# A change to a kernel

A Trainium2 kernel in raw Bass. Each change is traced through the code before it is run; then its result is given, and at the end why.

## The inputs

From the reference program:

~~~python
kernel_name = 'mk_decoder_preln_d1_seqx_r4_d0e231'
~~~

The reference program's inputs, by name, type and shape:

~~~text
x: float32 [32, 256, 256]
ctx_1024: float32 [32, 256, 256]
L0_attn_wq: float32 [256, 256]
L0_attn_bq: float32 [256]
L0_attn_wk: float32 [256, 16]
L0_attn_bk: float32 [16]
L0_attn_wv: float32 [256, 16]
L0_attn_bv: float32 [16]
L0_attn_wo: float32 [256, 256]
L0_attn_bo: float32 [256]
L0_xattn_Wi: float32 [256, 256]
L0_xattn_bi: float32 [256]
L0_xattn_Wg: float32 [256, 256]
L0_xattn_bg: float32 [256]
L0_xattn_A: float32 [256, 256]
L0_xattn_Bm: float32 [256, 256]
L0_xattn_Wo: float32 [256, 256]
L0_xattn_bo: float32 [256]
L0_xattn_decay: float32 [1, 16, 1]
L0_ffn_weight_int8: int8 [256, 256]
L0_ffn_weight_scale: float32 [256, 1]
L0_ffn_bias: float32 [256]
~~~

## The kernel

This version passes the check below. Parts that the changes do not touch are left out, as marked.

~~~python
from contextlib import ExitStack
import concourse.bass as bass
from concourse import mybir
ALU = mybir.AluOpType
ACT = mybir.ActivationFunctionType
F32 = mybir.dt.float32
BF16 = mybir.dt.bfloat16
F16 = mybir.dt.float16
I8 = mybir.dt.int8
AX_X = mybir.AxisListType.X
AX_XY = mybir.AxisListType.XY
RMAX = bass.bass_isa.ReduceOp.max
P = 128
B = 32
S = 256
D = 256
H = 16
HD = D // H
KD = D // P
NTOK = B * S
LN_EPS = 1e-5
QUANT_EPS = 1e-5
ROUND = 1.5 * 2.0 ** 23
GATE_SCALE = 1024.0
LN, QKV, MAXES, MAXROW, SCORES, TAIL, GATE = range(7)
RING = 4
STEPS = 16
Q_PART = [0, 0, 0, 1, 1, 2]
K_PART = [0, 1, 2, 0, 1, 0]
MROW = HD * len(K_PART)
T_ORDER = [("xhat", QKV, 1, 0), ("max", MAXROW, 1, 0), ("xn2", GATE, 1, 0), ("attn", TAIL, 1, 0), ("v", QKV, 1, 0),
           ("ctx", TAIL, 1, 0)]
H_ORDER = [("pv", TAIL, 4, 3), ("heads", TAIL, 4, 3), ("pv", SCORES, 4, 0), ("heads", SCORES, 4, 0),
# ... lines 34 to 36 left out
class Slot:
    def __init__(self, g, j):
        self.g, self.j = g, j
    def c(self, stage):
        return self.j - stage
    def active(self, stage):
        return not isinstance(self.g, int) or 0 <= RING * self.g + self.c(stage) < B
    def batch(self, stage):
        return self.g * RING + self.c(stage)
    def ring(self, stage, n=RING):
        return self.c(stage) % n
    def count(self, stage, per, m):
        return self.g * (RING * per) + (per * self.c(stage) + m)
    def ring_count(self, stage, per, n=RING):
        return self.g * (RING // n * per) + per * (self.c(stage) // n + 1)
    def before(self):
        return Slot(self.g, self.j - 1)
def wait(eng, sem, value):
    if isinstance(value, int) and value <= 0:
        return
    eng.wait_ge(sem, value)
def slots(eng, body, weights=lambda: None, ahead=3):
    for g in range(2):
        for j in range(RING):
            if g == 0 and j == ahead:
                weights()
            body(Slot(g, j))
    with eng.Fori(2, B // RING) as g:
        for j in range(RING):
            body(Slot(g, j))
    for g in range(B // RING, B // RING + 2):
        for j in range(RING):
            body(Slot(g, j))
def chunks(eng, *parts):
    def work(n, i):
        for do, lag in parts:
            if not isinstance(n, int) or 0 <= 4 * n + i - lag < S // 8:
                do(n, i - lag)
    for n in range(2):
        for i in range(4):
            work(n, i)
    with eng.Fori(2, S // 32) as n:
        for i in range(4):
            work(n, i)
    for i in range(max(lag for _, lag in parts)):
        work(S // 32, i)
def bass_decoder_layer(nc, x, ctx_in, wq, bq, wk, bk, wv, bv, wo, bo, Wi, bi, Wg, bg, A, Bm, Wo, bo2, decay,
                       w8, wscale, bias, row_masks, out):
    with ExitStack() as st:
        def sb(name, shape, dt=F32):
            return st.enter_context(nc.sbuf_tensor(name, shape, dt))
        def psum(name, shape, dt=F32):
            return st.enter_context(nc.psum_tensor(name, shape, dt))
        def sem(name):
            return st.enter_context(nc.semaphore(name))
        q_dram = nc.dram_tensor("q_parts", (RING, 3, D, S), BF16).ap()
        x2_dram = nc.dram_tensor("x2_rows", (S, B, D), F32).ap()
        drive_dram = nc.dram_tensor("drive_rows", (S, B, D), F32).ap()
        ident = sb("ident", [P, P])
        identb = sb("identb", [P, P], BF16)
        wq_sb = sb("wq_sb", [P, KD, D])
        wkv_sb = sb("wkv_sb", [P, KD, P])
        wo_sb = sb("wo_sb", [P, KD, D])
        WiT = sb("WiT", [P, KD, D])
        WgT = sb("WgT", [P, KD, D])
        AT = sb("AT", [P, KD, D])
# ... lines 103 to 105 left out
        Apart = sb("Apart", [P, 3, KD, D], BF16)
        bq_c = sb("bq_c", [P, KD])
        kv_bias = sb("kv_bias", [P, 1])
        masks = sb("masks", [P, 4])
        bi_c = sb("bi_c", [P, KD])
        bg_c = sb("bg_c", [P, KD])
# ... lines 112 to 154 left out
        ln3 = sb("ln3", [P, 2, 8])
        amax = sb("amax", [P, NTOK // P])
        gm = sb("gm", [P, 4])
        srow = sb("srow", [P, D])
        dblk, xblk = cin[:, :, 0, :], xin[:, :, 0, :]
        state = xres
        gnow = attn[:, :, :].rearrange("p k (t b) -> p k t b", b=B)
# ... lines 162 to 165 left out
        bank = [psum(f"bank{i}", [P, 512]) for i in range(8)]
        mbank, sbank, pvbank, tbank = bank[0:2], bank[2:4], bank[4][:, 0:S], bank[5]
        hbank = bank[4][:, S:2 * S]
        dbank = bank[6:8]
        names = """qkv_loaded w_ready ident_set wkv_zero const_set setup_t setup_e
            x_raw ln1_stats ln1_moments ln1_eps ln1_rstd xhat_ready xhatT_ready
            q_biased q_high q_res q_mid q_low q_stored k_steps v_ready
            max_scores max_taken max_row scores_ready probs_ready pv_ready pv_copied sums_inv heads_ready
            attnT_ready bias_added x2_ready x2_biased x2_stored ln2_stats ln2_moments ln2_eps ln2_rstd xn2_ready
            csq_ready r_ready gated inp_ready th_ready gate_ready mixed drive_ready drive_stored kv_copied w8_cast
            a_scaled a_parts state_zero gates_ready drive_turned u_high u_full u_low step_summed state_ready rows_ready
            x3_ready ln3_stats ln3_moments ln3_eps ln3_rstd xn3_ready amax_ready x3_biased
            own_max all_max scale_ready scale_inv srow_ready
# ... lines 179 to 182 left out
        V = lambda n: sems[n]
        x_loaded = [sem(f"x_loaded{i}") for i in range(2)]
        res_loaded = [sem(f"res_loaded{i}") for i in range(2)]
        q_loaded = [sem(f"q_loaded{i}") for i in range(RING)]
        dblk_loaded = [sem(f"dblk_loaded{i}") for i in range(2)]
        xblk_loaded = [sem(f"xblk_loaded{i}") for i in range(2)]
        out_stored = [sem(f"out_stored{i}") for i in range(4)]
        max_loaded = [sem(f"max_loaded{i}") for i in range(RING)]
        EMPTIED = {"xhat": "xhatT_ready", "heads": "heads_ready", "ctx": "csq_ready", "attn": "attnT_ready",
# ... lines 192 to 194 left out
        EMPTIED_PER = {"q": 2, "gate": 2, "inp": 2}
        def bank_reader(order, s, i):
            for back in range(1, len(order) + 1):
                name, stage, uses, which = order[i - back]
                t = s if i >= back else s.before()
                if t.active(stage):
                    per = EMPTIED_PER.get(name, 1)
                    return V(EMPTIED[name]), t.count(stage, uses * per, (which + 1) * per)
            return V("const_set"), 3
        def bank_free(pe, order, s, i):
            at, value = bank_reader(order, s, i)
            wait(pe, at, value)
        block = st.enter_context(nc.Block())
        N_QKV = 1 + KD + 1 + 2 * KD + 2
        N_LOADS = 2 + 5 + 2 * KD + KD + 3 + 1
# ... lines 210 to 212 left out
        def state_of(q):
            at = B * (4 * (q % 2) + q % 8 // 2)
            return state[:, q // 8, :, at:at + B]
        def wait_alone(eng, *waits):
            waits = [(at, value if isinstance(value, int) else eng.compute_val(value)) for at, value in waits]
            eng.wait_ge(V("const_set"), 3)
            for at, value in waits:
                wait(eng, at, value)
        @block.gpsimd
        def _(pl):
            pl.memset(ident[:, :], 0.0).then_inc(V("ident_set"), 1)
            pl.memset(wkv_sb[:, :, :], 0.0).then_inc(V("wkv_zero"), 1)
            pl.memset(kv_bias[:, :], 0.0).then_inc(V("wkv_zero"), 1)
            pl.wait_ge(V("ident_set"), 1)
            pl.affine_select(out=ident[:, :], in_=ident[:, :], compare_op=ALU.not_equal, fill=1.0, base=0,
                             pattern=[[-1, P]], channel_multiplier=1).then_inc(V("ident_set"), 1)
            pl.memset(power[:, :], -0.5).then_inc(V("const_set"), 1)
            pl.memset(vst[:, :, :, :], 1.0).then_inc(V("const_set"), 1)
            pl.wait_ge(V("ident_set"), 2)
            pl.tensor_copy(identb[:, :], ident[:, :]).then_inc(V("const_set"), 1)
            pl.wait_ge(V("const_set"), 3)
            def body(s):
                if s.active(TAIL):
                    if isinstance(s.g, int) and s.batch(TAIL) == 0:
                        pl.wait_ge(V("w_ready"), 16 * N_LOADS)
                    i = s.ring(TAIL, 2)
                    pl.wait_ge(res_loaded[i], s.ring_count(TAIL, 32, 2))
                    for k in range(KD):
                        ins = pl.tensor_tensor(xres[:, i, k, :], xres[:, i, k, :], bo_row[:, :], ALU.add)
                    ins.then_inc(V("bias_added"), 1)
                if s.active(QKV):
                    pl.wait_ge(V("q_high"), s.count(QKV, 1, 1))
                    pl.tensor_tensor(qres[:, :, :], qf[:, :, :], qpart[:, 0], ALU.subtract).then_inc(V("q_res"), 1)
                    pl.wait_ge(V("q_mid"), s.count(QKV, 1, 1))
                    pl.wait_ge(V("q_res"), s.count(QKV, 1, 1))
                    pl.tensor_tensor(qpart[:, 2], qres[:, :, :], qpart[:, 1], ALU.subtract).then_inc(V("q_low"), 1)
                for stage, t, n in ((TAIL, ln2, "ln2"), (LN, ln1, "ln1")):
                    if s.active(stage):
                        wait_alone(pl, (V(n + "_moments"), s.count(stage, 1, 1)))
                        pl.tensor_scalar(t[:, :, 7], t[:, :, 7], LN_EPS, None, ALU.add).then_inc(V(n + "_eps"), 1)
                        pl.wait_ge(V(n + "_eps"), s.count(stage, 1, 1))
                        pl.tensor_tensor(t[:, :, 7], t[:, :, 7], power[:, :], ALU.pow).then_inc(V(n + "_rstd"), 1)
                if s.active(TAIL):
                    pl.wait_ge(V("xn2_ready"), s.count(TAIL, 1, 1))
                    for k in range(KD):
                        ins = pl.tensor_tensor(xres[:, i, k, :], xres[:, i, k, :], bo2_row[:, :], ALU.add)
                    ins.then_inc(V("x2_biased"), 1)
            slots(pl, body)
            def rstd(n, c):
                i = c % 2
                wait_alone(pl, (V("ln3_moments"), n * 4 + (c + 1)))
                pl.tensor_scalar(ln3[:, i, 7:8], ln3[:, i, 7:8], LN_EPS, None, ALU.add).then_inc(V("ln3_eps"), 1)
                pl.wait_ge(V("ln3_eps"), n * 4 + (c + 1))
                pl.tensor_tensor(ln3[:, i, 7:8], ln3[:, i, 7:8], power[:, 0:1], ALU.pow).then_inc(V("ln3_rstd"), 1)
            def add_bias(n, c):
                pl.wait_ge(V("xn3_ready"), n * 4 + (c + 1))
                row = x3[:, bass.ds(n * 4 + c, 1), :].rearrange("p a d -> p (a d)")
                pl.tensor_tensor(row, row, bias_row[:, :], ALU.add).then_inc(V("x3_biased"), 1)
            def step16(n):
                for c in range(4):
                    if not (isinstance(n, int) and 4 * n + c < 3):
                        rstd(n, c - 3)
                        add_bias(n, c - 3)
            step16(0)
            with pl.Fori(1, S // 16) as n:
                step16(n)
            rstd(S // 16, -3)
            add_bias(S // 16, -3)
            for c in (-2, -1):
                rstd(S // 16, c)
            for c in (-2, -1):
                add_bias(S // 16, c)
            pl.wait_ge(V("own_max"), 1)
            pl.partition_all_reduce(gm[:, 1:2], gm[:, 0:1], P, RMAX).then_inc(V("all_max"), 1)
            def add_residual(n, i):
                pl.wait_ge(V("ff_rescaled"), n * 4 + (i + 1))
                pl.tensor_tensor(yout[i % 4], yout[i % 4], x3[:, bass.ds(n * 8 + 2 * i, 2), :], ALU.add)\
                  .then_inc(V("out_ready"), 1)
            chunks(pl, (add_residual, 0))
        @block.sync
        def _(sp):
            def load(dst, src):
                sp.dma_start(dst, src).then_inc(V("qkv_loaded"), 16)
            load(wq_sb[:, :, :], wq.rearrange("(k p) n -> p k n", p=P))
            for k in range(KD):
                load(bq_c[:, k:k + 1], bq[k * P:(k + 1) * P].rearrange("(p a) -> p a", a=1))
            load(masks[:, :], row_masks)
            def load_later(dst, src):
                sp.dma_start(dst, src).then_inc(V("w_ready"), 16)
            def load_weights():
                for (dst, _, _), src in zip(turned, (Wi, Wg, A, Bm, Wo)):
                    load_later(dst, src.rearrange("(k p) n -> p k n", p=P))
                for dst, src in ((wo_sb, wo), (w8_raw, w8)):
                    load_later(dst[:, :, :], src.rearrange("(k p) n -> p k n", p=P))
                for dst, src in ((bi_c, bi), (bg_c, bg)):
                    for k in range(KD):
                        load_later(dst[:, k:k + 1], src[k * P:(k + 1) * P].rearrange("(p a) -> p a", a=1))
                for k in range(KD):
                    load_later(decay_c[:, k:k + 1], decay[0, 8 * k:8 * k + 8, :].rearrange("h (a b) -> h a b", a=1).broadcast_to((8, HD, 1)))
                for dst, src in ((bo_row, bo), (bo2_row, bo2), (bias_row, bias)):
                    load_later(dst[:, :], src.rearrange("(a n) -> a n", a=1).broadcast_to((P, D)))
                load_later(scale_row[:, :], wscale.rearrange("n a -> a n").broadcast_to((P, D)))
            def rows(t, s, stage):
                return t[bass.ds(s.batch(stage), 1), :, :].rearrange("a (k p) d -> p (a k) d", p=P)
            def time_rows(t, s, stage):
                return t[:, bass.ds(s.batch(stage), 1), :].rearrange("(k p) a d -> p (k a) d", p=P)
            def body(s):
                if s.active(LN):
                    i = s.ring(LN, 2)
                    wait(sp, V("xhat_ready"), s.count(LN, 1, -1))
                    sp.dma_start(xin[:, i], rows(x, s, LN)).then_inc(x_loaded[i], 16)
                if s.active(SCORES):
                    i = s.ring(SCORES, 2)
                    wait_alone(sp, (V("x2_stored"), s.count(SCORES, 16, -16)), (V("t_ctx"), s.count(SCORES, 1, -1)))
                    sp.dma_start(xres[:, i], rows(x, s, SCORES)).then_inc(res_loaded[i], 16)
                    sp.dma_start(cin[:, i], rows(ctx_in, s, SCORES)).then_inc(res_loaded[i], 16)
                if s.active(MAXROW):
                    r = s.ring(MAXROW)
                    sp.wait_ge(V("max_row"), s.count(MAXROW, 1, 1))
                    for k in range(KD):
                        sp.dma_start(qx[MROW:MROW + 1, r, :, k * P:(k + 1) * P], mneg[H * k:H * (k + 1), :])\
                          .then_inc(max_loaded[r], 16)
                if s.active(QKV):
                    r = s.ring(QKV)
                    wait_alone(sp, (V("q_low"), s.count(QKV, 1, 1)), (q_loaded[r], s.ring_count(QKV, 96) - 96))
                    sp.dma_start(q_dram[r].rearrange("a (m p) q -> p (a m) q", p=P),
                                 qpart[:, :, :, :].rearrange("p a m q -> p (a m) q")).then_inc(V("q_stored"), 16)
                    wait_alone(sp, (V("q_stored"), s.count(QKV, 16, 16)),
                               (V("scores_ready"), s.count(QKV, STEPS, -3 * STEPS)))
                    for i, part in enumerate(Q_PART):
                        sp.dma_start(qx[HD * i:HD * (i + 1), r],
                                     q_dram[r, part].rearrange("(h d) q -> d h q", d=HD)).then_inc(q_loaded[r], 16)
                if s.active(TAIL):
                    sp.wait_ge(V("x2_biased"), s.count(TAIL, 1, 1))
                    sp.dma_start(time_rows(x2_dram, s, TAIL), xres[:, s.ring(TAIL, 2)]).then_inc(V("x2_stored"), 16)
                if s.active(GATE):
                    sp.wait_ge(V("drive_ready"), s.count(GATE, 1, 1))
                    sp.dma_start(time_rows(drive_dram, s, GATE), drive[:, :, :]).then_inc(V("drive_stored"), 16)
# ... lines 351 to 353 left out
            def load_drive(n, c):
                wait(sp, V("drive_turned"), n * 4 + (c - 1))
                sp.dma_start(dblk[:, c % 2], drive_dram[bass.ds(n * 16 + 4 * c, 4), :, :].rearrange("t b d -> (t b) d"))\
                  .then_inc(dblk_loaded[c % 2], 16)
            def load_residual(n, c):
                wait(sp, V("x3_ready"), n * 4 + (c - 1))
                eight = x2_dram[bass.ds(n * 16 + 8 * (c // 2), 8), :, :].rearrange("(t two) b d -> two t b d", two=2)
                sp.dma_start(xblk[:, c % 2], eight[c % 2]).then_inc(xblk_loaded[c % 2], 16)
            def step16(n):
                for c in range(4):
                    load_drive(n, c)
                    if not (isinstance(n, int) and 4 * n + c < 2):
                        load_residual(n, c - 2)
            step16(0)
            with sp.Fori(1, S // 16) as n:
                step16(n)
            for c in (-2, -1):
                load_residual(S // 16, c)
            def store(n, i):
                sp.wait_ge(V("out_ready"), n * 4 + (i + 1))
                sp.dma_start(out[:, bass.ds(n * 32 + 8 * i, 8), :].rearrange("b (t two) d -> t b (two d)", two=2),
                             yout[i % 4].rearrange("p two d -> p (two d)")).then_inc(out_stored[i % 4], 16)
            chunks(sp, (store, 0))
            for i in range(4):
                sp.wait_ge(out_stored[i], 16 * (S // 32))
        @block.tensor
        def _(pe):
            pe.wait_ge(V("qkv_loaded"), 16 * N_QKV)
            pe.wait_ge(V("const_set"), 3)
            def turn_weights():
                pe.wait_ge(V("w_ready"), 16 * N_LOADS)
                for n, (src, dst, _) in enumerate(turned):
                    if dst is W8T:
                        pe.wait_ge(V("w8_cast"), 1)
                    wait(pe, V("setup_e"), n - 1)
                    for k in range(KD):
                        for m in range(KD):
                            ins = pe.transpose(sbank[n % 2][:, k * D + m * P:k * D + (m + 1) * P],
                                               src[:, m, k * P:(k + 1) * P], ident[:, :])
                    ins.then_inc(V("setup_t"), 1)
                pe.wait_ge(V("setup_e"), len(turned))
            def turn4(src, signal):
                for k in range(KD):
                    for m in range(KD):
                        ins = pe.transpose(tbank[:, k * S + m * P:k * S + (m + 1) * P], src[:, m, k * P:(k + 1) * P],
                                           ident[:, :])
                ins.then_inc(signal, 1)
            def dense(dst, w, act, signal):
                for m in range(KD):
                    for k in range(KD):
                        ins = pe.matmul(dst[:, m * S:(m + 1) * S], w[:, k, m * P:(m + 1) * P], act[:, k, :],
                                        start=(k == 0), stop=(k == KD - 1))
                ins.then_inc(signal, 1)
            def weigh(s, stage, k4, i):
                r = s.ring(stage)
                pe.wait_ge(V("probs_ready"), s.count(stage, STEPS, 4 * k4 + 4))
                if k4 == 0:
                    pe.wait_ge(V("v_ready"), s.count(stage, 1, 1))
                bank_free(pe, H_ORDER, s, i)
                for kt in range(KD):
                    for j in range(4):
                        ins = pe.matmul(pvbank[32 * j:32 * (j + 1), :], vst[:, r, kt, :], prob[:, k4 % 2, kt, j, :],
                                        start=(kt == 0), stop=(kt == KD - 1), skip_group_check=True)
                ins.then_inc(V("pv_ready"), 1)
            def turn_heads(s, stage, k4, i):
                pe.wait_ge(V("pv_copied"), s.count(stage, 4, k4 + 1))
                bank_free(pe, H_ORDER, s, i)
                for m in range(KD):
                    ins = pe.transpose(hbank[:, m * P:(m + 1) * P], pvs[:, m * P:(m + 1) * P], ident[:, :])
                ins.then_inc(V("t_heads"), 1)
            def body(s):
                for step in range(STEPS):
                    if s.active(SCORES):
# ... lines 427 to 432 left out
                        pe.matmul(sbank[step % 2][:, :], kb[0:MROW + 1, r, kt * P:(kt + 1) * P], qx[0:MROW + 1, r, h:h + 2, :],
                                  start=True, stop=True).then_inc(V("scores_ready"), 1)
                    if s.active(MAXES):
                        r = s.ring(MAXES)
# ... lines 437 to 439 left out
                        wait(pe, V("max_taken"), s.count(MAXES, STEPS, step - 1))
                        m, h = step // 8, 2 * (step % 8)
                        for e in range(2):
                            ins = pe.matmul(mbank[step % 2][:, e * S:(e + 1) * S], qx[0:MROW, r, h + e, m * P:(m + 1) * P],
                                            ka[0:MROW, r, :], start=True, stop=True)
                        ins.then_inc(V("max_scores"), 1)
                    if step == 0 and s.active(QKV):
                        pe.wait_ge(V("xhat_ready"), s.count(QKV, 1, 1))
                        bank_free(pe, T_ORDER, s, 0)
                        turn4(xhat, V("t_xhat"))
                    if step == 1 and s.active(TAIL):
                        weigh(s, TAIL, 3, 0)
                    if step == 2:
                        if s.active(QKV):
                            pe.wait_ge(V("xhatT_ready"), s.count(QKV, 1, 1))
                            bank_free(pe, D0_ORDER, s, 0)
                            dense(dbank[0], wq_sb, xhatT, V("d_q"))
                        if s.active(MAXROW):
                            pe.wait_ge(V("max_taken"), s.count(MAXROW, STEPS, STEPS))
                            bank_free(pe, T_ORDER, s, 1)
                            pe.transpose(tbank[0:32, 0:P], mx[:, s.ring(MAXROW, 2), :], ident[:, :]).then_inc(V("t_max"), 1)
                    if step == 3:
                        if s.active(TAIL):
                            turn_heads(s, TAIL, 3, 1)
                        if s.active(GATE):
                            pe.wait_ge(V("xn2_ready"), s.count(GATE, 1, 1))
                            bank_free(pe, T_ORDER, s, 2)
                            turn4(xn2, V("t_xn2"))
                    if step == 4 and s.active(QKV):
# ... lines 469 to 495 left out
                    if step == 8 and s.active(QKV):
                        wait_alone(pe, (V("kv_copied"), s.count(QKV, 1, 1)), bank_reader(T_ORDER, s, 4))
                        for m in range(KD):
                            ins = pe.transpose(tbank[:, m * HD:(m + 1) * HD], kf[MROW:MROW + HD, 0, m * P:(m + 1) * P],
                                               ident[MROW:MROW + HD, MROW:MROW + HD])
                        ins.then_inc(V("t_v"), 1)
                    if step == 9 and s.active(SCORES):
# ... lines 503 to 516 left out
                    if step in (12, 14) and s.active(GATE):
# ... lines 518 to 522 left out
                        for m in range(KD):
                            for k in range(KD):
                                ins = pe.matmul(dbank[1][:, m * D:(m + 1) * D], act[:, k, m * P:(m + 1) * P],
                                                w[:, k, :], start=(act is inp and m == 0 and k == 0),
                                                stop=(act is mix and k == KD - 1), skip_group_check=True)
                        if act is mix:
                            ins.then_inc(V("d_drive"), 1)
                    if step == 15 and s.active(SCORES):
                        turn_heads(s, SCORES, 2, 7)
            slots(pe, body, turn_weights)
            pe.wait_ge(V("a_parts"), 3)
            pe.wait_ge(V("drive_ready"), B)
            def rows_quarter(n, c, part):
                half, k = part // 2, part % 2
                if part == 0:
                    wait(pe, V("x3_ready"), n * 4 + (c - 1))
                    pe.wait_ge(V("state_ready"), n * 16 + 8 * (c // 2 + 1))
                ins = pe.matmul(sbank[c % 2][:, half * P:(half + 1) * P], state[:, c % 4 // 2, k, c % 2 * P:(c % 2 + 1) * P],
                                WoT[:, k, half * P:(half + 1) * P], start=(k == 0), stop=(k == KD - 1))
                if part == 3:
                    ins.then_inc(V("rows_ready"), 1)
            def step16(n):
                for q in range(16):
                    i, q4 = q // 4, q % 4
                    acc = mbank[i % 2][:, 0:KD * P].rearrange("p (m t b) -> p m t b", m=KD, b=B)[:, :, q4, :]
                    if q4 == 0:
                        pe.wait_ge(dblk_loaded[i % 2], n * 32 + 16 * (i // 2 + 1))
                        wait(pe, V("state_ready"), n * 16 + (4 * i - 4))
                        for m in range(KD):
                            ins = pe.matmul(mbank[i % 2][:, m * P:(m + 1) * P], dblk[:, i % 2, m * P:(m + 1) * P],
                                            ident[:, :], start=(m == 0), stop=False, is_transpose=True,
                                            skip_group_check=True)
                        ins.then_inc(V("drive_turned"), 1)
                    if not (isinstance(n, int) and 4 * n + i < 2):
                        rows_quarter(n, i - 2, q4)
                    pe.wait_ge(V("u_high"), n * 16 + (q + 1))
                    for rhs, ws in ((uh, 3), (ul, 2)):
                        for k in range(KD):
                            if rhs is ul:
                                pe.wait_ge(V("u_low"), n * 32 + (2 * q + k + 1))
                            for w in range(ws):
                                for m in range(KD):
                                    ins = pe.matmul(acc[:, m], Apart[:, w, k, m * P:(m + 1) * P], rhs[:, q % 2, k, :],
                                                    start=False, stop=(rhs is ul and k == KD - 1 and w == ws - 1),
                                                    skip_group_check=True)
                    ins.then_inc(V("step_summed"), 1)
            step16(0)
            with pe.Fori(1, S // 16) as n:
                step16(n)
            for c in (-2, -1):
                for part in range(4):
                    rows_quarter(S // 16, c, part)
            def turn(n, i):
                pe.wait_ge(V("ff_rounded"), n * 4 + (i + 1))
                wait(pe, V("ff_copied"), n * 4 + (i - 3))
                tb = bank[4 + i % 4][:, 0:256].bitcast(BF16).rearrange("p (k b q) -> p k b q", k=KD, b=2)
                for k in range(KD):
                    for blk in range(2):
                        ins = pe.transpose(tb[:, k, blk, :], quant[i % 4][:, k, blk, :], identb[:, :])
                ins.then_inc(V("ff_turned"), 1)
            def product(n, i):
                pe.wait_ge(V("ff_copied"), n * 4 + (i + 1))
                wait(pe, V("ff_rescaled"), n * 4 + (i - 3))
                for blk in range(2):
                    for k in range(KD):
                        ins = pe.matmul(bank[i % 4][:, blk * D:(blk + 1) * D], quantT[i % 4][:, k, blk, :], W8T[:, k, :],
                                        start=(k == 0), stop=(k == KD - 1))
                ins.then_inc(V("ff_summed"), 1)
            chunks(pe, (product, 2), (turn, 0))
        @block.scalar
        def _(act):
            def copy(dst, src, signal, func=ACT.Copy, **kw):
                act.activation(dst, src, func, **kw).then_inc(V(signal), 1)
            def load(dst, src):
                act.dma_start(dst, src).then_inc(V("qkv_loaded"), 16)
            act.wait_ge(V("wkv_zero"), 2)
            for k in range(KD):
                load(wkv_sb[:, k, MROW:MROW + HD], wv[k * P:(k + 1) * P, :])
                load(wkv_sb[:, k, 0:MROW].rearrange("p (g n) -> p g n", g=6),
                     wk[k * P:(k + 1) * P, :].rearrange("p (a n) -> p a n", a=1).broadcast_to((P, 6, HD)))
            load(kv_bias[MROW:MROW + HD, :], bv.rearrange("(p a) -> p a", a=1))
            load(kv_bias[0:MROW, :], bk.rearrange("(a p b) -> a p b", a=1, b=1).broadcast_to((6, HD, 1)))
            act.wait_ge(V("qkv_loaded"), 16 * N_QKV)
            act.wait_ge(V("const_set"), 3)
            def turned_weights():
                act.wait_ge(V("w_ready"), 16 * N_LOADS)
                copy(turned[-1][0], w8_raw[:, :, :].bitcast(I8), "w8_cast")
                copy(bg_c[:, :], bg_c[:, :], "bg_halved", scale=0.5)
                for n, (_, dst, scale) in enumerate(turned):
                    act.wait_ge(V("setup_t"), n + 1)
                    copy(dst[:, :, :].rearrange("p k n -> p (k n)"), sbank[n % 2][:, :], "setup_e", scale=scale)
                act.wait_ge(V("bg_halved"), 1)
            def pv_copy(s, stage, k4):
                act.wait_ge(V("pv_ready"), s.count(stage, 4, k4 + 1))
                wait(act, V("t_heads"), s.count(stage, 4, k4))
                copy(pvs[:, :], pvbank, "pv_copied")
            def body(s):
                for step in range(STEPS):
# ... lines 621 to 627 left out
                             scale=1.0 / D ** 0.5)
                    if step == 1 and s.active(QKV):
                        act.wait_ge(V("t_xhat"), s.count(QKV, 1, 1))
                        wait(act, V("d_kv"), s.count(QKV, 1, 0))
                        copy(xhatT[:, :, :].rearrange("p k q -> p (k q)"), tbank[:, :], "xhatT_ready")
                    if step == 2:
                        if s.active(TAIL):
                            pv_copy(s, TAIL, 3)
                        if s.active(MAXROW):
                            act.wait_ge(V("t_max"), s.count(MAXROW, 1, 1))
                            if s.before().active(MAXROW):
                                wait(act, max_loaded[s.before().ring(MAXROW)], s.before().ring_count(MAXROW, 32))
                            copy(mneg[:, :], tbank[0:32, 0:P], "max_row", scale=-1.0)
                    if step == 3 and s.active(QKV):
                        act.wait_ge(V("d_q"), s.count(QKV, 1, 1))
                        wait(act, V("q_res"), s.count(QKV, 1, 0))
                        for m in range(KD):
                            copy(qf[:, m, :], dbank[0][:, m * S:(m + 1) * S], "q_biased", ACT.Identity, bias=bq_c[:, m:m + 1])
                    if step == 4 and s.active(QKV):
                        act.wait_ge(V("q_biased"), s.count(QKV, 2, 2))
                        wait(act, V("q_stored"), s.count(QKV, 16, 0))
                        copy(qpart[:, 0], qf[:, :, :], "q_high")
                    if step == 5 and s.active(QKV):
                        act.wait_ge(V("d_kv"), s.count(QKV, 1, 1))
                        wait(act, V("t_v"), s.count(QKV, 1, 0))
                        wait(act, V("k_steps"), s.count(QKV, 6, 0))
                        copy(kf[:, 0, :], dbank[1][:, 0:S], "kv_copied", ACT.Identity, bias=kv_bias[:, 0:1])
                    if step == 6:
                        if s.active(SCORES):
# ... lines 657 to 692 left out
            def gates(n, i):
                wait(act, V("u_full"), n * 32 + (8 * i - 8))
                at = 4 * (i % 2)
                copy(gnow[:, :, at:at + 4, :], gate[:, :, bass.ds(n * 16 + 4 * i, 4), :], "gates_ready")
            def step16(n, last=False):
                for q in range(16):
                    i, q4 = q // 4, q % 4
                    if q % 8 == 0:
                        wait(act, V("rows_ready"), n * 4 + (i - 2))
                    act.wait_ge(V("step_summed"), n * 16 + (q + 1))
                    copy(state_of(q),
                         mbank[i % 2][:, 0:KD * P].rearrange("p (m t b) -> p m t b", m=KD, b=B)[:, :, q4, :],
                         "state_ready", ACT.Tanh)
                    if q4 == 1 and i < 3:
                        gates(n, i + 1)
                    if q4 == 1 and i == 3 and not last:
                        gates(n + 1, 0)
            gates(0, 0)
            step16(0)
            with act.Fori(1, S // 16 - 1) as n:
                step16(n)
            step16(S // 16 - 1, last=True)
            act.wait_ge(V("scale_inv"), 1)
            def divide(n, i):
                wait(act, V("ff_rounded"), n * 4 + (i - 3))
                act.activation(scaled[i % 4].rearrange("p k (t b) -> p k t b", b=B),
                               gate[:, :, bass.ds(n * 32 + 8 * i, 8), :], ACT.Copy,
                               scale=gm[:, 3:4]).then_inc(V("ff_scaled"), 1)
            def turned_out(n, i):
                act.wait_ge(V("ff_turned"), n * 4 + (i + 1))
                wait(act, V("ff_summed"), n * 4 + (i - 3))
                copy(quantT[i % 4].rearrange("p k b q -> p (k b q)"), bank[4 + i % 4][:, 0:256].bitcast(BF16), "ff_copied")
            chunks(act, (divide, 0), (turned_out, 2))
        @block.vector
        def _(dve):
            dve.wait_ge(V("qkv_loaded"), 16 * N_QKV)
            def heads_sums(s, stage, k4):
                dve.wait_ge(V("t_heads"), s.count(stage, 4, k4 + 1))
                t = hbank[:, 0:KD * P].rearrange("p (m j n) -> p m j n", m=KD, j=4)
                dve.reciprocal(rsum[:, :, :], t[:, :, :, HD]).then_inc(V("sums_inv"), 1)
            def heads_scaled(s, stage, k4):
                dve.wait_ge(V("sums_inv"), s.count(stage, 4, k4 + 1))
                t = hbank[:, 0:KD * P].rearrange("p (m j n) -> p m j n", m=KD, j=4)
                if k4 == 0:
                    wait(dve, V("t_attn"), s.count(stage, 1, 0))
                for m in range(KD):
                    ins = dve.tensor_tensor(attn[:, m, 64 * k4:64 * (k4 + 1)].rearrange("p (j n) -> p j n", j=4),
                                            t[:, m, :, 0:HD],
                                            rsum[:, m, :].rearrange("p (j a) -> p j a", a=1).broadcast_to((P, 4, HD)), ALU.mult)
                ins.then_inc(V("heads_ready"), 1)
            def stats(src, t, n):
                for m in range(KD):
                    ins = dve.bn_stats(t[:, m, 0:6], src[:, m, :])
                ins.then_inc(V(n + "_stats"), 1)
            def moments(s, stage, t, n):
                wait_alone(dve, (V(n + "_stats"), s.count(stage, 1, 1)))
                for m in range(KD):
                    ins = dve.bn_aggr(t[:, m, 6:8], t[:, m, 0:6])
                ins.then_inc(V(n + "_moments"), 1)
            def norm(s, stage, src, t, dst, n, ready):
                dve.wait_ge(V(n + "_rstd"), s.count(stage, 1, 1))
                for m in range(KD):
                    ins = dve.tensor_scalar(dst[:, m, :], src[:, m, :], t[:, m, 6:7], t[:, m, 7:8], ALU.subtract, ALU.mult)
                ins.then_inc(V(ready), 1)
            def k_step(s, n):
                r = s.ring(QKV)
                if n == 0:
                    dve.wait_ge(V("kv_copied"), s.count(QKV, 1, 1))
                    dve.tensor_scalar(kf[:, 1, :], kf[:, 0, :], masks[:, 0:1], None, ALU.mult).then_inc(V("k_steps"), 1)
                    return
                dve.wait_ge(V("k_steps"), s.count(QKV, 6, n))
                if n == 1 or n == 3:
                    ins = dve.tensor_copy(kh[:, n // 2, :], kf[:, 1 + n // 2, :])
                if n == 2:
                    ins = dve.scalar_tensor_tensor(out=kf[:, 2, :], in0=kh[:, 0, :], scalar=masks[:, 1:2], in1=kf[:, 1, :],
                                                   op0=ALU.mult, op1=ALU.add)
                if n == 4:
                    wait(dve, V("max_scores"), s.count(QKV, STEPS, -3 * STEPS))
                    ins = dve.scalar_tensor_tensor(out=ka[:, r, :], in0=kh[:, 1, :], scalar=masks[:, 2:3], in1=kf[:, 2, :],
                                                   op0=ALU.mult, op1=ALU.add)
                if n == 5:
                    wait(dve, V("scores_ready"), s.count(QKV, STEPS, -3 * STEPS))
                    ins = dve.tensor_scalar(kb[:, r, :], ka[:, r, :], masks[:, 3:4], None, ALU.add)
                ins.then_inc(V("k_steps"), 1)
            def body(s):
                tail, x2 = s.active(TAIL), xres[:, s.ring(TAIL, 2)]
                for step in range(STEPS):
                    if s.active(MAXES):
# ... lines 781 to 784 left out
                        dve.tensor_reduce(mx[:, s.ring(MAXES, 2), H * m + h:H * m + h + 2],
                                          mbank[step % 2][:, :].rearrange("p (e q) -> p e q", e=2), AX_X, ALU.max)\
                           .then_inc(V("max_taken"), 1)
                    stage, k4 = {3: (TAIL, 3), 7: (SCORES, 0), 11: (SCORES, 1), 15: (SCORES, 2)}.get(step, (None, None))
                    heads = k4 is not None and s.active(stage)
                    if heads:
                        heads_sums(s, stage, k4)
# ... lines 792 to 839 left out
                    if step == 15 and s.active(GATE):
                        dve.tensor_scalar(gate[:, :, :, bass.ds(s.batch(GATE), 1)].rearrange("p k q a -> p k (q a)"),
                                          th[:, :, :], 0.5 * GATE_SCALE, 0.5 * GATE_SCALE, ALU.mult, ALU.add)\
                           .then_inc(V("gate_ready"), 1)
# ... lines 844 to 858 left out
            dve.wait_ge(V("state_zero"), 1)
            def row_work(n, c, piece):
                i = c % 2
                done = n * 4 + (c + 1)
                row = x3[:, bass.ds(n * 4 + c, 1), :].rearrange("p a d -> p (a d)")
                xn3 = gate[:, :, bass.ds(n * 16 + 4 * c, 4), :]
                if piece == 0:
                    dve.wait_ge(V("rows_ready"), done)
                    dve.wait_ge(xblk_loaded[i], n * 32 + 16 * (c // 2 + 1))
                    dve.tensor_tensor(row, sbank[i][:, 0:D], xblk[:, i], ALU.add).then_inc(V("x3_ready"), 1)
                if piece == 1:
                    wait_alone(dve, (V("x3_ready"), done))
                    dve.bn_stats(ln3[:, i, 0:6], row).then_inc(V("ln3_stats"), 1)
                    wait_alone(dve, (V("ln3_stats"), done))
                    dve.bn_aggr(ln3[:, i, 6:8], ln3[:, i, 0:6]).then_inc(V("ln3_moments"), 1)
                if piece == 2:
                    dve.wait_ge(V("ln3_rstd"), done)
                    dve.tensor_scalar(xn3, row.rearrange("p (k t b) -> p k t b", k=KD, b=B), ln3[:, i, 6:7], ln3[:, i, 7:8],
                                      ALU.subtract, ALU.mult).then_inc(V("xn3_ready"), 1)
                if piece == 3:
                    dve.wait_ge(V("xn3_ready"), done)
                    dve.tensor_reduce(amax[:, bass.ds(n * 4 + c, 1)], xn3, mybir.AxisListType.XYZ, ALU.max,
                                      apply_absolute_value=True).then_inc(V("amax_ready"), 1)
            def step16(n):
                for q in range(16):
                    i, j = q // 4, q % 2
                    last = state_of((q - 1) % 16)
                    summed, *halves = (v if isinstance(n, int) else dve.compute_val(v)
                                       for v in (n * 16 + q, n * 32 + (2 * q + 1), n * 32 + (2 * q + 2)))
                    if q % 4 == 0:
                        dve.wait_ge(V("gates_ready"), n * 4 + (i + 1))
                    g = gnow[:, :, q % 8, :]
                    wait(dve, V("state_ready"), summed)
                    dve.tensor_tensor(uh[:, j], g, last, ALU.mult).then_inc(V("u_high"), 1)
                    for k in range(KD):
                        dve.tensor_tensor(u[:, j, k], g[:, k], last[:, k], ALU.mult).then_inc(V("u_full"), 1)
                    for k in range(KD):
                        dve.wait_ge(V("u_full"), halves[k])
                        dve.tensor_tensor(ul[:, j, k], u[:, j, k], uh[:, j, k], ALU.subtract).then_inc(V("u_low"), 1)
                    if not (isinstance(n, int) and 4 * n + i < 3):
                        row_work(n, i - 3, q % 4)
            step16(0)
            with dve.Fori(1, S // 16) as n:
                step16(n)
            for piece in range(4):
                row_work(S // 16, -3, piece)
            for piece in range(4):
                for c in (-2, -1):
                    row_work(S // 16, c, piece)
            dve.wait_ge(V("amax_ready"), NTOK // P)
            dve.tensor_reduce(gm[:, 0:1], amax[:, :], AX_X, ALU.max).then_inc(V("own_max"), 1)
            dve.wait_ge(V("all_max"), 1)
            dve.tensor_scalar(gm[:, 2:3], gm[:, 1:2], 1.0 / 127.0, QUANT_EPS, ALU.mult, ALU.max).then_inc(V("scale_ready"), 1)
            dve.wait_ge(V("scale_ready"), 1)
            dve.reciprocal(gm[:, 3:4], gm[:, 2:3]).then_inc(V("scale_inv"), 1)
            dve.tensor_scalar(srow[:, :], scale_row[:, :], gm[:, 2:3], None, ALU.mult).then_inc(V("srow_ready"), 1)
            dve.wait_ge(V("srow_ready"), 1)
            dve.wait_ge(V("x3_biased"), NTOK // P)
            def clip(n, i):
                done = n * 4 + (i + 1)
                dve.wait_ge(V("ff_scaled"), done)
                dve.tensor_scalar(scaled[i % 4], scaled[i % 4], 127.0, -128.0, ALU.min, ALU.max)\
                   .then_inc(V("ff_clipped"), 1)
            def rescale(n, i):
                dve.wait_ge(V("ff_summed"), n * 4 + (i + 1))
                wait(dve, out_stored[i % 4], 16 * (n + i // 4))
                dve.tensor_tensor(yout[i % 4], bank[i % 4][:, :].rearrange("p (b d) -> p b d", b=2),
                                  srow[:, :].rearrange("p (a d) -> p a d", a=1).broadcast_to((P, 2, D)), ALU.mult)\
                   .then_inc(V("ff_rescaled"), 1)
            def to_integer(n, i):
                done = n * 4 + (i + 1)
                dve.wait_ge(V("ff_clipped"), done)
                wait(dve, V("ff_turned"), done - 4)
                dve.tensor_scalar(quant[i % 4].rearrange("p k b q -> p k (b q)"), scaled[i % 4], ROUND, -ROUND,
                                  ALU.add, ALU.add).then_inc(V("ff_rounded"), 1)
            chunks(dve, (clip, 0), (rescale, 4), (to_integer, 0))
_INS = ["x", "ctx_1024", "L0_attn_wq", "L0_attn_bq", "L0_attn_wk", "L0_attn_bk", "L0_attn_wv", "L0_attn_bv",
# ... lines 936 to 938 left out
def kernel(**inputs):
    import numpy as _np
    import concourse.bacc as _bacc
    from concourse import mybir as _mybir
    from concourse.bass_utils import run_bass_kernel_spmd as _run
    nc = _bacc.Bacc("TRN2", target_bir_lowering=False, num_devices=1)
    arrays, args = {}, []
    row_masks = _np.zeros((P, 4), _np.float32)
    for i, part in enumerate(K_PART):
        at = slice(HD * i, HD * (i + 1))
        row_masks[at, 0] = 1.0
        row_masks[at, 1] = -1.0 if part >= 1 else 0.0
        row_masks[at, 2] = -1.0 if part >= 2 else 0.0
    row_masks[MROW, 3] = 1.0
    for name, a in [(n, inputs[n]) for n in _INS] + [("row_masks", row_masks)]:
        a = _np.ascontiguousarray(a)
# ... lines 955 to 957 left out
        args.append(nc.dram_tensor(f"in_{name}_dram", a.shape, _mybir.dt.from_np(a.dtype), kind="ExternalInput").ap())
    args.append(nc.dram_tensor("out_0_dram", (B, S, D), F32, kind="ExternalOutput").ap())
    bass_decoder_layer(nc, *args)
    r = _run(nc, [arrays], core_ids=[0])
    return r.results[0]["out_0_dram"]
~~~

## The check

Each version is built for the chip and then run in the instruction-level simulator with its race detector on. The run must end, and the outputs must be finite and agree with the reference within bounds. A version can fail by a data race, a semaphore race, a deadlock, NaN or inf, wrong values, a read of memory that it has not written, or a refusal by the build. The simulator fills memory that was never written with NaN and refuses most reads of bytes that still belong to an earlier tile.

## Change 1, to the kernel above

~~~diff
--- before.py
+++ after.py
@@ -49,6 +49,8 @@
         return self.g * (RING * per) + (per * self.c(stage) + m)
     def ring_count(self, stage, per, n=RING):
         return self.g * (RING // n * per) + per * (self.c(stage) // n + 1)
+    def first(self, stage):
+        return isinstance(self.g, int) and self.batch(stage) == 0
     def before(self):
         return Slot(self.g, self.j - 1)
 def wait(eng, sem, value):
@@ -233,7 +235,7 @@
             pl.wait_ge(V("const_set"), 3)
             def body(s):
                 if s.active(TAIL):
-                    if isinstance(s.g, int) and s.batch(TAIL) == 0:
+                    if s.first(TAIL):
                         pl.wait_ge(V("w_ready"), 16 * N_LOADS)
                     i = s.ring(TAIL, 2)
                     pl.wait_ge(res_loaded[i], s.ring_count(TAIL, 32, 2))
@@ -276,12 +278,9 @@
             step16(0)
             with pl.Fori(1, S // 16) as n:
                 step16(n)
-            rstd(S // 16, -3)
-            add_bias(S // 16, -3)
-            for c in (-2, -1):
-                rstd(S // 16, c)
-            for c in (-2, -1):
-                add_bias(S // 16, c)
+            for work in (rstd, add_bias):
+                for c in (-3, -2, -1):
+                    work(S // 16, c)
             pl.wait_ge(V("own_max"), 1)
             pl.partition_all_reduce(gm[:, 1:2], gm[:, 0:1], P, RMAX).then_inc(V("all_max"), 1)
             def add_residual(n, i):
@@ -293,13 +292,13 @@
         def _(sp):
             def load(dst, src):
                 sp.dma_start(dst, src).then_inc(V("qkv_loaded"), 16)
-            load(wq_sb[:, :, :], wq.rearrange("(k p) n -> p k n", p=P))
-            for k in range(KD):
-                load(bq_c[:, k:k + 1], bq[k * P:(k + 1) * P].rearrange("(p a) -> p a", a=1))
-            load(masks[:, :], row_masks)
             def load_later(dst, src):
                 sp.dma_start(dst, src).then_inc(V("w_ready"), 16)
             def load_weights():
+                load(wq_sb[:, :, :], wq.rearrange("(k p) n -> p k n", p=P))
+                for k in range(KD):
+                    load(bq_c[:, k:k + 1], bq[k * P:(k + 1) * P].rearrange("(p a) -> p a", a=1))
+                load(masks[:, :], row_masks)
                 for (dst, _, _), src in zip(turned, (Wi, Wg, A, Bm, Wo)):
                     load_later(dst, src.rearrange("(k p) n -> p k n", p=P))
                 for dst, src in ((wo_sb, wo), (w8_raw, w8)):
@@ -378,7 +377,6 @@
                 sp.wait_ge(out_stored[i], 16 * (S // 32))
         @block.tensor
         def _(pe):
-            pe.wait_ge(V("qkv_loaded"), 16 * N_QKV)
             pe.wait_ge(V("const_set"), 3)
             def turn_weights():
                 pe.wait_ge(V("w_ready"), 16 * N_LOADS)
@@ -451,6 +449,8 @@
                         weigh(s, TAIL, 3, 0)
                     if step == 2:
                         if s.active(QKV):
+                            if s.first(QKV):
+                                pe.wait_ge(V("qkv_loaded"), 16 * N_QKV)
                             pe.wait_ge(V("xhatT_ready"), s.count(QKV, 1, 1))
                             bank_free(pe, D0_ORDER, s, 0)
                             dense(dbank[0], wq_sb, xhatT, V("d_q"))
@@ -602,7 +602,6 @@
                      wk[k * P:(k + 1) * P, :].rearrange("p (a n) -> p a n", a=1).broadcast_to((P, 6, HD)))
             load(kv_bias[MROW:MROW + HD, :], bv.rearrange("(p a) -> p a", a=1))
             load(kv_bias[0:MROW, :], bk.rearrange("(a p b) -> a p b", a=1, b=1).broadcast_to((6, HD, 1)))
-            act.wait_ge(V("qkv_loaded"), 16 * N_QKV)
             act.wait_ge(V("const_set"), 3)
             def turned_weights():
                 act.wait_ge(V("w_ready"), 16 * N_LOADS)
@@ -639,6 +638,8 @@
                                 wait(act, max_loaded[s.before().ring(MAXROW)], s.before().ring_count(MAXROW, 32))
                             copy(mneg[:, :], tbank[0:32, 0:P], "max_row", scale=-1.0)
                     if step == 3 and s.active(QKV):
+                        if s.first(QKV):
+                            act.wait_ge(V("qkv_loaded"), 16 * N_QKV)
                         act.wait_ge(V("d_q"), s.count(QKV, 1, 1))
                         wait(act, V("q_res"), s.count(QKV, 1, 0))
                         for m in range(KD):
@@ -725,7 +726,6 @@
             chunks(act, (divide, 0), (turned_out, 2))
         @block.vector
         def _(dve):
-            dve.wait_ge(V("qkv_loaded"), 16 * N_QKV)
             def heads_sums(s, stage, k4):
                 dve.wait_ge(V("t_heads"), s.count(stage, 4, k4 + 1))
                 t = hbank[:, 0:KD * P].rearrange("p (m j n) -> p m j n", m=KD, j=4)
@@ -757,6 +757,8 @@
             def k_step(s, n):
                 r = s.ring(QKV)
                 if n == 0:
+                    if s.first(QKV):
+                        dve.wait_ge(V("qkv_loaded"), 16 * N_QKV)
                     dve.wait_ge(V("kv_copied"), s.count(QKV, 1, 1))
                     dve.tensor_scalar(kf[:, 1, :], kf[:, 0, :], masks[:, 0:1], None, ALU.mult).then_inc(V("k_steps"), 1)
                     return
@@ -900,11 +902,10 @@
             step16(0)
             with dve.Fori(1, S // 16) as n:
                 step16(n)
-            for piece in range(4):
-                row_work(S // 16, -3, piece)
-            for piece in range(4):
-                for c in (-2, -1):
-                    row_work(S // 16, c, piece)
+            for pieces in ((0, 1), (2, 3)):
+                for c in (-3, -2, -1):
+                    for piece in pieces:
+                        row_work(S // 16, c, piece)
             dve.wait_ge(V("amax_ready"), NTOK // P)
             dve.tensor_reduce(gm[:, 0:1], amax[:, :], AX_X, ALU.max).then_inc(V("own_max"), 1)
             dve.wait_ge(V("all_max"), 1)
~~~

### Trace

1. The hunks in order.
 - `Slot.first(stage)` is new: integer `g` and `batch(stage) == 0`.
 - Pool's `w_ready` guard is now spelled `s.first(TAIL)`.
 - Pool's drain becomes all `rstd` for c = -3, -2, -1, then all `add_bias`. It touches `ln3`, `x3`, `ln3_eps`, `ln3_rstd`, `x3_biased`.
 - On sync, the loads of `wq_sb`, `bq_c` and `masks` (`qkv_loaded`) move from the top of the block into `load_weights`.
 - The `qkv_loaded` wait leaves the top of PE, and a first-slot wait appears at PE step 2.
 - The same happens on ACT, with the new wait at step 3.
 - The same happens on DVE, with the new wait in `k_step` n == 0.
 - DVE's drain becomes pieces 0 and 1 for three chunks, then pieces 2 and 3 for three chunks. It touches `ln3`, `x3`, `gate`, `amax`, `xblk`, `sbank`.

2. `first`: for QKV, `c(1) = j - 1`, so `batch` is 0 at g = 0, j = 1. For TAIL (stage 5) it is g = 1, j = 1, batch 4 + (1 - 5) = 0. Both fall in the two unrolled groups. In the `Fori`, `g` is not an int, so the result is False. At g = 8, j = 0 the QKV batch is 31, and afterwards it exceeds 31. The guard fires exactly once, and the Pool rewrite is equivalent.

3. Removed `qkv_loaded` waits: which reads came after them? The total is `N_QKV = 1 + 2 + 1 + 4 + 2 = 10`. Sync gives 1 + 2 + 1 = 4 loads and ACT gives 2 × 2 + 2 = 6, so the threshold of 160 needs every load and no partial sum can meet it.
 - PE's first read of `wq_sb` is `dense(dbank[0], wq_sb, ...)` at step 2, after the new wait. The kv product signalled by `d_kv` is in unprinted lines; `dbank[1]` is consumed at ACT step 5. The printed step-0 transposes use only `xhat` and `ident`, and `const_set` covers `ident`.
 - ACT reads `bq_c` at step 3 after the new wait, and `kv_bias` at step 5, later on the same engine.
 - DVE reads `masks` first in `k_step` n == 0, after the new wait; pieces 1 to 5 follow it on that engine.
 These reads are closed by the moved waits.

4. Can sync reach the moved loads? Its body at j = 1 (QKV active) waits `V("q_low")` ≥ 1. That needs `q_biased`, hence `d_q`, hence PE's `qkv_loaded` ≥ 160. With sync's `slots` call at the default `ahead=3`, the loads would stand behind the body of j = 1 and nothing would move. With `ahead=1` they go out after body j = 0, whose LN load does not need them, and before body j = 1. The call itself lies in lines 351 to 353, left out. `ahead` is a parameter that PE's call leaves at its default. The printed lines cannot decide this place, so it remains only a risk.

5. DVE drain, with n = 16. Chunk c = -3 has `done` = 62 and `i = c % 2` = 1. Chunk c = -2 has `done` = 63 and i = 0. Chunk c = -1 has `done` = 64 and i = 1. The tile is `ln3 = sb("ln3", [P, 2, 8])`, so chunks -3 and -1 share `ln3[:, 1]`.
 Old order: pieces 0 to 3 of -3, then the pair -2, -1. Piece 2 of -3 waited `ln3_rstd` ≥ 62 and read the slot before any `bn_stats` of -1.
 New order: (-3: 0, 1), (-2: 0, 1), (-1: 0, 1), then (-3: 2, 3), and so on. Three chunks are open over two slots.

6. Does anything keep DVE's chunk -1 out of slot 1 until chunk -3 has been normalised? Piece 0 of -1 waits `rows_ready` ≥ 64 and `xblk_loaded[1]` ≥ 16·32 + 16·(-1//2 + 1) = 512. PE's `rows_quarter(16, -1, 0)` waits `x3_ready` ≥ 62 and `state_ready` ≥ 256. Sync's `load_residual(16, -1)` waits `x3_ready` ≥ 62. Piece 1 waits `x3_ready` ≥ 64, then `ln3_stats` ≥ 64. None of these depends on `ln3_rstd` or `xn3_ready` of -3. The slot is not protected.

7. Pool side. `rstd(16, -3)` waits `ln3_moments` ≥ 62, then adds eps and takes the power in place on `ln3[:, 1, 7:8]`. DVE's `bn_aggr(ln3[:, 1, 6:8], ...)` for -1 is the increment that takes `ln3_moments` to 64. Pool at 62 has no order against it: Pool's accesses for -3 follow moment 62, while DVE's write follows `ln3_stats` 64. Two engines write the same column, and the engines are independent processors unless a semaphore orders them, as the Trainium skill's architecture page states.

8. A second pair in the same bytes: DVE's piece 2 of -3 waits only `ln3_rstd` ≥ 62, then reads `ln3[:, 1, 6:7]` and `7:8`. Pool's `rstd(16, -1)` waits `ln3_moments` ≥ 64, which DVE raised before that piece 2. So Pool's eps add and power for -1 can run while DVE reads the column for -3. No wait in either direction separates them.

9. Values: by program order `bn_aggr` of -1 precedes the normalisation of -3, so chunk -3 is normalised with the mean of -1, on every schedule. Those rows are finite and wrong, but the unordered accesses come at or before that point.

10. Deadlock in the drain? Pool's three `rstd` need moments 62, 63, 64, which DVE raises before its first `ln3_rstd` wait. DVE's piece 2 then waits for 62 to 64, and Pool's `add_bias` waits `xn3_ready` 62 to 64. There is no cycle. `x3` rows are distinct per chunk. `sbank[1]` and `xblk[:, 1]` are refilled only after `x3_ready` ≥ 62, so those two-slot buffers are safe and only `ln3` is not.

11. Weighing: the moved loads look balanced, apart from the unseen `ahead` on sync, which would mean a hang before the drain if it is 3. The printed lines establish the `ln3` overlap: three chunks in two slots, with Pool and DVE touching `ln3[:, 1, 7:8]` unordered. The wrong values of step 9 come from the same overlap and would be met after it. The forecast is a data race reported on `ln3` in the drain.

Verdict before the run: it fails with a data race (chance of passing: 3 in 100).

### Result

The version failed with a data race.

~~~text
RaceCondition: Single-core race (core 0)
WRITE(ln3) without proper synchronization with prior op WRITE(ln3) which is Pool instruction #517, but this WRITE is only synchronized with Pool instructions through #514.
Prior Instruction I-428 :  PL TensorTensor wait:S[ln3_eps]>=62 out=[dt.float32@ln3_set+15:[[16, 128], [1, 1]]] in=[dt.float32@ln3_set+15:[[16, 128], [1, 1]], dt.float32@power_set:[[2, 128], [1, 1]]] op=AluOpType.pow  update:S[ln3_rstd]++1
Current Instruction I-8706 : DVE BNStatsAggregate wait:S[ln3_stats]>=64 out=[dt.float32@ln3_set+14:[[16, 128], [1, 2]]] in=[dt.float32@ln3_set+8:[[16, 128], [1, 6]]]  update:S[ln3_moments]++1
~~~

## Trying a fix

Step 7 found it: the prior write, Pool's `pow` at `ln3_set+15` behind `ln3_eps` >= 62, is `rstd(16, -3)`; the current one, DVE's `BNStatsAggregate` behind `ln3_stats` >= 64, covers `ln3_set+14` and +15 for chunk -1. Three open chunks need distinct slots.

~~~diff
--- before.py
+++ after.py
@@ -155,5 +155,5 @@
         uh = sb("uh", [P, 2, KD, B], F16)
         ul = sb("ul", [P, 2, KD, B], F16)
-        ln3 = sb("ln3", [P, 2, 8])
+        ln3 = sb("ln3", [P, 4, 8])
         amax = sb("amax", [P, NTOK // P])
         gm = sb("gm", [P, 4])
@@ -262,5 +262,5 @@
             slots(pl, body)
             def rstd(n, c):
-                i = c % 2
+                i = c % 4
                 wait_alone(pl, (V("ln3_moments"), n * 4 + (c + 1)))
                 pl.tensor_scalar(ln3[:, i, 7:8], ln3[:, i, 7:8], LN_EPS, None, ALU.add).then_inc(V("ln3_eps"), 1)
@@ -861,5 +861,5 @@
             dve.wait_ge(V("state_zero"), 1)
             def row_work(n, c, piece):
-                i = c % 2
+                i, l = c % 2, c % 4
                 done = n * 4 + (c + 1)
                 row = x3[:, bass.ds(n * 4 + c, 1), :].rearrange("p a d -> p (a d)")
@@ -871,10 +871,10 @@
                 if piece == 1:
                     wait_alone(dve, (V("x3_ready"), done))
-                    dve.bn_stats(ln3[:, i, 0:6], row).then_inc(V("ln3_stats"), 1)
+                    dve.bn_stats(ln3[:, l, 0:6], row).then_inc(V("ln3_stats"), 1)
                     wait_alone(dve, (V("ln3_stats"), done))
-                    dve.bn_aggr(ln3[:, i, 6:8], ln3[:, i, 0:6]).then_inc(V("ln3_moments"), 1)
+                    dve.bn_aggr(ln3[:, l, 6:8], ln3[:, l, 0:6]).then_inc(V("ln3_moments"), 1)
                 if piece == 2:
                     dve.wait_ge(V("ln3_rstd"), done)
-                    dve.tensor_scalar(xn3, row.rearrange("p (k t b) -> p k t b", k=KD, b=B), ln3[:, i, 6:7], ln3[:, i, 7:8],
+                    dve.tensor_scalar(xn3, row.rearrange("p (k t b) -> p k t b", k=KD, b=B), ln3[:, l, 6:7], ln3[:, l, 7:8],
                                       ALU.subtract, ALU.mult).then_inc(V("xn3_ready"), 1)
                 if piece == 3:
~~~

Chunks -3, -2 and -1 now take slots 1, 2 and 3 on both engines, so neither the moments nor the normalisation meet another chunk's column. Four chunks per `n` keep `c % 4` consistent through the loops. `sbank` and `xblk` keep two slots under their old waits. The tile grows by 64 bytes per partition; left-out allocations make the space total the main risk, a small one. Chance of passing: 92 in 100.

The patched version passed the check.

The pass bears out that the shared slot was the fault, in the simulator; the patched version was not run on a chip. It cures the fault: `c % 4` keeps the three open chunks apart on both engines, and the regrouped drains stay whole. The price is 64 bytes per partition. That this fits beside the left-out allocations was a guess, which the run confirms.

## Why change 1 failed

The deciding rule, that accesses of two engines to the same bytes, at least one of them a write, need an order by semaphores, comes from the message and the Trainium skill's architecture page. The original drain ran all four pieces of -3 first, so `dve.wait_ge(V("ln3_rstd"), done)` covered the pow before the slot was reused. A chip can be harmed (not run): DVE may overwrite the variance before Pool's add or pow, and chunk -3 may take another chunk's statistics.

The trace in hindsight. Steps 5 to 7 decided it: two slots, and no wait for `ln3_rstd` >= 62 before the `bn_aggr` of -1.

Step 9 is false in "on every schedule". Piece 2 of -3 directly follows that `bn_aggr` on DVE and waits only `ln3_rstd` >= 62. The Trainium skill's VectorE page reports that a `[P,1]` statistic from `tensor_reduce`, used as the next op's scalar operand with no semaphore between, was read stale. By the same reasoning the old mean may be read here on a chip.

Step 4 rested on left-out lines. The run reached the drain, which lies behind those loads, so its doubt about a hang is settled. The second pair of step 8 is absent from the patched version: chunk -3 lies in slot 1 and chunk -1 in slot 3, so Pool's power for -1 and DVE's read for -3 touch different columns.

To carry over. When a loop is regrouped by piece, count for each shared buffer how many chunks are at once between their first write to it and their last read of it, and compare that with its slots. Check that the wait on the other engine's last access to a slot still precedes the write that reuses it.
